# A change to a kernel

A Trainium2 kernel in raw Bass. Each change is traced through the code before it is run; then its result is given, and at the end why.

## The inputs

The reference program's inputs, by name, type and shape:

~~~text
x: float32 [64, 128, 128]
ctx_512: float32 [64, 77, 64]
L0_attn_W_in: float32 [512, 128]
L0_attn_b_in: float32 [512]
L0_attn_W_x: float32 [40, 256]
L0_attn_b_x: float32 [40]
L0_attn_W_dt: float32 [256, 8]
L0_attn_b_dt: float32 [256]
L0_attn_A_log: float32 [256, 16]
L0_attn_D: float32 [256]
L0_attn_W_out: float32 [128, 256]
L0_attn_b_out: float32 [128]
L0_xattn_ln1_g: float32 [128]
L0_xattn_ln1_b: float32 [128]
L0_xattn_ln2_g: float32 [128]
L0_xattn_ln2_b: float32 [128]
L0_xattn_a1_wq: float32 [16, 128, 32]
L0_xattn_a1_wk: float32 [16, 128, 32]
L0_xattn_a1_wv: float32 [16, 128, 32]
L0_xattn_a1_li1_w: float32 [512, 128]
L0_xattn_a1_li1_b: float32 [128]
L0_xattn_a1_lnx_g: float32 [128]
L0_xattn_a1_lnx_b: float32 [128]
L0_xattn_a1_lny_g: float32 [128]
L0_xattn_a1_lny_b: float32 [128]
L0_xattn_a1_ln3_g: float32 [128]
L0_xattn_a1_ln3_b: float32 [128]
L0_xattn_a1_li2_w: float32 [128, 512]
L0_xattn_a1_li2_b: float32 [512]
L0_xattn_a1_li3_w: float32 [512, 128]
L0_xattn_a1_li3_b: float32 [128]
L0_xattn_a2_wq: float32 [16, 128, 32]
L0_xattn_a2_wk: float32 [16, 64, 32]
L0_xattn_a2_wv: float32 [16, 64, 32]
L0_xattn_a2_li1_w: float32 [512, 128]
L0_xattn_a2_li1_b: float32 [128]
L0_xattn_a2_lnx_g: float32 [128]
L0_xattn_a2_lnx_b: float32 [128]
L0_xattn_a2_lny_g: float32 [64]
L0_xattn_a2_lny_b: float32 [64]
L0_xattn_a2_ln3_g: float32 [128]
L0_xattn_a2_ln3_b: float32 [128]
L0_xattn_a2_li2_w: float32 [128, 512]
L0_xattn_a2_li2_b: float32 [512]
L0_xattn_a2_li3_w: float32 [512, 128]
L0_xattn_a2_li3_b: float32 [128]
L0_ffn_W_r: float32 [128, 128]
L0_ffn_W_k: float32 [128, 128]
L0_ffn_W_v: float32 [128, 128]
L0_ffn_mu_r: float32 [128]
L0_ffn_mu_k: float32 [128]
L1_attn_q1_w: float32 [128, 128]
L1_attn_k1_w: float32 [128, 128]
L1_attn_k2_w: float32 [128, 128]
L1_attn_gw_w: float32 [1, 8]
L1_attn_sw_w: float32 [1, 8]
L1_attn_c_proj_w: float32 [128, 128]
L1_xattn_Wq: float32 [128, 128]
L1_xattn_bq: float32 [128]
L1_xattn_Wk: float32 [64, 128]
L1_xattn_bk: float32 [128]
L1_xattn_Wv: float32 [64, 128]
L1_xattn_bv: float32 [128]
L1_xattn_Wo: float32 [128, 128]
L1_xattn_bo: float32 [128]
L1_ffn_centroids: float32 [8, 128]
L1_ffn_gamma: float32 [8, 128]
L1_ffn_beta: float32 [8, 128]
L1_ffn_W1: float32 [8, 512, 128]
L1_ffn_b1: float32 [8, 512]
L1_ffn_W2: float32 [8, 128, 512]
L1_ffn_b2: float32 [8, 128]
~~~

## The kernel

This version passes the check below. Parts that the changes do not touch are left out, as marked.

~~~python
from contextlib import ExitStack
import numpy as np
import concourse.bass as bass
from concourse import mybir
F32 = mybir.dt.float32
BF16 = mybir.dt.bfloat16
I32 = mybir.dt.int32
U32 = mybir.dt.uint32
ALU = mybir.AluOpType
ACT = mybir.ActivationFunctionType
AX = mybir.AxisListType
T = 128
C = 128
P = 128
GROUP = 4
GT = GROUP * T
EPS = 1e-5
def needed(count):
    return not (isinstance(count, int) and count <= 0)
def bcast(ap, dim, n):
    shape = list(ap.shape)
    return ap.unsqueeze(dim).broadcast_to(shape[:dim] + [n] + shape[dim:])
# ... lines 23 to 33 left out
        self.stack, self.sems = ExitStack(), []
        return self
    def sb(self, name, shape, dt=F32):
        return self.stack.enter_context(self.nc.sbuf_tensor(f"{self.name}_{name}", shape, dt))
    def bank(self, name):
        return self.stack.enter_context(self.nc.psum_tensor(f"{self.name}_{name}", [P, 512], F32))
# ... lines 40 to 52 left out
        self.at, self.n, self.parts = {}, 0, []
    def add(self, name, a):
        a = np.asarray(a)
        assert a.ndim == 2 and a.shape[0] <= P
        self.at[name] = (self.n, a.shape)
        self.parts.append(a)
        self.n += a.shape[1]
    def packed(self):
        out = np.zeros((P, self.n), np.float32)
        for (at, shape), a in zip(self.at.values(), self.parts):
# ... lines 63 to 65 left out
        at, (rows, cols) = self.at[name]
# ... lines 67 to 82 left out
def ssm_phase(nc, env, name, wd, w):
    X, XB, XC, NG = env["X"], env["XB"], env["XC"], env["NG"]
# ... lines 85 to 88 left out
    PJ, N_ACT, DT, YS = 10, 9, 4, 2
# ... lines 90 to 92 left out
    with Phase(nc, name) as ph:
        wt = ph.sb("wt", [P, w.n])
        V = lambda k: w.view(wt, k)
        ident, w_in, b_in, w_x, b_x, w_xB, b_xB, w_dt, b_dt, a_log, d_skip, w_out, bor, block32 = (V(k) for k in (
            "ident", "w_in", "b_in", "w_x", "b_x", "w_xB", "b_xB", "w_dt", "b_dt", "a_log", "d_skip", "w_out", "bor",
            "block32"))
        RX = w_x.shape[1] // 2
        xT = ph.sb("xT", [P, 2, GT])
# ... lines 101 to 122 left out
        pj = [ph.bank(f"pj{i}") for i in range(2)]
# ... lines 124 to 131 left out
        mark = ph.sem("mark")
# ... lines 133 to 156 left out
        def run(eng, head, step, ahead=None):
# ... lines 158 to 208 left out
            def head(g, slot, p):
                at = g * N_ACT
                if p == 0:
                    pe.wait_ge(xT_in[slot], 8 * (g - slot) + 16)
                    for j in range(2):
                        if needed(at - 1 + j):
                            pe.wait_ge(proj_read, at - 1 + j)
                        pe.matmul(pj[j][:, :], w_in[:, j * P:(j + 1) * P], xT[:, slot, :]).then_inc(proj_mm, 1)
                if p == 1:
                    pe.wait_ge(proj_read, at + 2)
                    pe.matmul(pj[0][0:RX, :], w_x[:, 0:RX], xi[:, slot, 0, :], start=True, stop=False)
                    pe.matmul(pj[0][0:RX, :], w_x[:, RX:2 * RX], xi[:, slot, 1, :], start=False, stop=True)\
                        .then_inc(proj_mm, 1)
                    for c in range(4):
                        for j in range(2):
                            mm = pe.matmul(pj[1][:, c * N:(c + 1) * N], xi[:, slot, j, c * P:(c + 1) * P],
                                           w_xB[:, j * N:(j + 1) * N], start=(j == 0), stop=(j == 1))
                    mm.then_inc(proj_mm, 1)
                if p == 2:
                    pe.wait_ge(proj_read, at + 3)
                    for j in range(2):
                        if j == 1:
                            pe.wait_ge(Bt_ready, g + 1)
                        pe.matmul(pj[j][:, :], w_dt[32:32 + 8, j * P:(j + 1) * P], dbc[32:32 + 8, :]).then_inc(proj_mm, 1)
                if p == 5:
                    for j in range(2):
                        pe.wait_ge(proj_read, at + 4 + j)
                        if j == 0 and needed(g - 1):
                            pe.wait_ge(r_ready, g - 1)
                        pe.matmul(pj[j][:, :], w_in[:, (2 + j) * P:(3 + j) * P], xT[:, slot, :]).then_inc(proj_mm, 1)
                if p == 6:
                    pe.wait_ge(dx_ready, g + 1)
                    for j in range(2):
                        pe.wait_ge(proj_read, at + 6 + j)
                        for c in range(4):
                            mm = pe.transpose(pj[j][:, c * P:(c + 1) * P], dx[:, j, c * P:(c + 1) * P], ident)
                        mm.then_inc(proj_mm, 1)
# ... lines 246 to 287 left out
        def _(act):
# ... lines 289 to 345 left out
            def step(g, slot):
                for p in range(U):
# ... lines 348 to 352 left out
                    if p == 6 and there(g - 1):
                        act.wait_ge(pool_step, g * 4)
                        for b in range(GROUP):
                            o = act.activation(X[:, (g - 1) * GROUP + b, :], r[:, b, :], ACT.Identity, scale=rstd[:, b:b + 1],
                                               bias=shift[:, b:b + 1])
# ... lines 358 to 371 left out
            def head(g, slot, p):
                if p == 1:
                    dve.wait_ge(proj_mm, g * PJ + 4)
                    if needed(g * GROUP):
                        dve.wait_ge(diag_ready, g * GROUP)
                    dve.tensor_tensor(Bt[:, :], pj[1][:, 0:GROUP * N], b_xB, ALU.add).then_inc(Bt_ready, 1)
                if p == 4:
                    dve.wait_ge(dt_ready, g * DT + 3)
                    if needed((g - 1) * U - 1):
                        dve.wait_ge(dA_ready, (g - 1) * U)
                    dve.scalar_tensor_tensor(delta[:, slot].rearrange("p a t -> p (a t)"),
                                             dtr[:, :, :].rearrange("p a t -> p (a t)"), 0.0,
                                             spl[:, :, :].rearrange("p a t -> p (a t)"), ALU.max, ALU.add)\
                        .then_inc(dt_ready, 1)
# ... lines 386 to 426 left out
            def head(g, slot, p):
                if p in (3, 4):
                    pool.wait_ge(Bt_ready, g + 1)
                    if needed((g - 1) * U):
                        pool.wait_ge(dB_mm, (g - 1) * U)
                    for c in ((0, 1) if p == 3 else (2, 3)):
                        pool.tensor_tensor(diag(slot, c).rearrange("p q (k t) -> p (q k) t", k=4),
                                           bcast(Bt[:, c * N:(c + 1) * N], 2, 32), bcast(block32, 1, N), ALU.mult)\
                            .then_inc(diag_ready, 1)
                if p == 5:
                    pool.wait_ge(dt_ready, (g + 1) * DT)
                    if needed(g * PJ):
                        pool.wait_ge(proj_mm, g * PJ)
                    for j in range(2):
                        o = pool.tensor_tensor(by_chunk(dx[:, j, :]), chunked(delta[:, slot, j, :]),
                                               by_chunk(xi[:, slot, j, :]), ALU.mult)
                    o.then_inc(dx_ready, 1)
# ... lines 444 to 473 left out
def wide_attention_phase(nc, env, name, wd, w, kind):
    X, XB, XC, NG = env["X"], env["XB"], env["XC"], env["NG"]
    own = kind == "self"
    D = 32
    HD = 16 * D
    TK = T if own else env["S"]
    CK = C if own else env["CTX"]
    NT = HD // P
    N = NG * GROUP
    SCALE = float(D) ** -0.5
    with Phase(nc, name) as ph:
        wt = ph.sb("wt", [P, w.n])
        V = lambda k: w.view(wt, k)
        ident, wq, wk, wv, wo, bor, gx, bx, gy, by, sel = (V(k) for k in (
            "ident", "wq", "wk", "wv", "wo", "bor", "gx", "bx", "gy", "by", "sel"))
        bias_q, bias_k, bias_v = ph.sb("bias_q", [P, NT]), ph.sb("bias_k", [P, NT]), ph.sb("bias_v", [P, HD])
# ... lines 490 to 492 left out
        xin = ph.sb("xin", [P, GROUP, C])
        xT = ph.sb("xT", [P, GT])
        qT = ph.sb("qT", [P, 2, NT, GT])
        kT = ph.sb("kT", [P, 2, NT, GROUP * TK])
# ... lines 497 to 501 left out
        if own:
# ... lines 503 to 509 stand in the diff
        pT = ph.sb("pT", [P, 2, 4, GT])
        rinv = ph.sb("rinv", [P, GT])
        oT = ph.sb("oT", [P, NT, T])
# ... lines 513 to 519 stand in the diff
             "loaded", "bias_mm", "folded", "power_set", "s1_mm", "max_ready", "split_ready", "turn_mm",
             "nmT_ready", "s2_mm", "exp_ready", "mask_ready", "sum_mm", "ln_ready", "rinv_ready", "pv_mm",
             "oT_ready", "out_mm", "out_read", "vec", "pool_step", "x1_normed", "x1_ready", "xin_ready",
             "x1b_ready", "proj_mm", "by_act", "by_dve", "xc_ready"))
        ctx_in = [ph.sem(f"ctx_in{i}") for i in range(2)]
        mark = ph.sem("mark")
# ... lines 526 to 558 stand in the diff
            for g in range(1, NG + 1):
# ... lines 560 to 565 stand in the diff
                return None
            return n, (g if p >= lag else g - 1), (p - lag) % GROUP, slot if p >= lag else 1 - slot
        @block.sync
        def _(sp):
            sp.dma_start(wt[:, :], wd).then_inc(loaded, 16)
            if own:
                table, padding = env["sorted"], env["padding"]
                n = (table.shape[0] - P) // padding.shape[0]
                sp.dma_start(table[0:n * padding.shape[0], :].rearrange("(n a r) w -> n a (r w)", n=n, a=16),
                             bcast(padding.rearrange("(a r) w -> a (r w)", a=16), 0, n)).then_inc(padded, 16)
                sp.dma_start(table[n * padding.shape[0]:, :], padding[0:P, :]).then_inc(padded, 16)
                sp.wait_ge(padded, 32)
            if not own:
                def fetch(g, slot):
                    if needed((g - 1) * NJ):
                        sp.wait_ge(proj_mm, (g - 1) * NJ)
                    sp.dma_start(ctx_t[0:TK, slot], env["ctx"][:, bass.ds(g * GROUP, GROUP), :]).then_inc(ctx_in[slot], 16)
# ... lines 583 to 589 left out
        def _(pe):
# ... lines 591 to 631 stand in the diff
                        rows = slice(32 * r, 32 * r + 32)
                        mm = pe.matmul(sc[r][:, j * TK:(j + 1) * TK], qT[rows, s, j, b * T:(b + 1) * T],
                                       kT[rows, s, j, b * TK:(b + 1) * TK])
# ... lines 635 to 646 left out
            def step(g, slot, rng):
                for p in rng:
                    if now := lagged(g, p, 0, slot):
# ... lines 650 to 655 stand in the diff
                            pe.wait_ge(exp_ready, 4 * (n - 2))
# ... lines 657 to 666 left out
                    if now := lagged(g, p, 4, slot):
                        n, _, b, s = now
                        pe.wait_ge(oT_ready, n + 1)
                        for j in range(NT):
# ... lines 671 to 676 stand in the diff
                        n, _, b, s = now
                        pe.wait_ge(nmT_ready, n + 1)
                        if ahead := lagged(g, p, 0, slot):
                            pe.wait_ge(max_ready, 4 * (ahead[0] + 1))
# ... lines 681 to 686 stand in the diff
                        n, gv, b, s = now
# ... lines 688 to 709 left out
        def _(act):
# ... lines 711 to 713 left out
            def empty(g, slot, n):
# ... lines 715 to 736 stand in the diff
                if needed(n - 1):
# ... lines 738 to 740 left out
            def step(g, slot, rng):
                for p in rng:
                    if now := lagged(g, p, 1, slot):
                        n, _, b, s = now
                        act.wait_ge(turn_mm, n + 1)
# ... lines 746 to 756 stand in the diff
                        n, _, b, s = now
# ... lines 758 to 762 left out
                        act.activation(rinv[:, :], rinv[:, :], ACT.Exp, scale=-1.0).then_inc(rinv_ready, 1)
            run(act, head, step)
        @block.vector
        def _(dve):
# ... lines 767 to 771 left out
            dve.wait_ge(bias_mm, 1)
            dve.tensor_scalar(bias_q[:, :], pj[0][:, 0:NT], SCALE, None, ALU.mult).then_inc(folded, 1)
            dve.tensor_copy(bias_k[:, :], pj[0][:, NT:2 * NT]).then_inc(folded, 1)
            dve.tensor_copy(bias_v[:, :], pj[1][:, 0:HD]).then_inc(folded, 1)
            dve.tensor_scalar(wq, wq, gx, None, ALU.mult).then_inc(folded, 1)
            dve.tensor_scalar(wk, wk, gy, None, ALU.mult).then_inc(folded, 1)
            dve.tensor_scalar(wv, wv, gy, None, ALU.mult).then_inc(folded, 1)
            dve.wait_ge(folded, FOLDED)
            def empty(g, slot, n):
                what, i, e = jobs[n]
# ... lines 782 to 791 stand in the diff
                    row_stats(dve, lambda b: X[:, at(b), :], stats[:, 0], mv[:, 0], vec, g * VEC, mark)
# ... lines 793 to 796 left out
                if own and k == "stats":
                    dve.wait_ge(x1_ready, g + 1)
                    dve.sem_inc(mark, 1)
# ... lines 800 to 820 left out
            def head(g, slot, p, at):
                if p is None:
                    if own:
                        norms(0, 0, "x1 stats")
                        norms(0, 0, "x1")
                    norms(0, 0, "stats")
                    if own:
                        norms(1, 1, "x1 stats")
                        norms(1, 1, "x1")
                    norms(0, 0, "inputs")
                elif at == 0 and p < 2:
                    norms(g, slot, ("stats", "inputs")[p])
# ... lines 833 to 839 stand in the diff
                for r in range(4):
                    dve.tensor_reduce(nmax[:, r, :], sc[r][:, 0:4 * TK].rearrange("p (h t) -> p h t", h=4),
                                      AX.X, ALU.max, negate=True).then_inc(max_ready, 1)
            def step(g, slot, rng):
                for p in rng:
# ... lines 845 to 857 left out
                    if now := lagged(g, p, 4, slot):
                        n, gv, b, s = now
# ... lines 860 to 865 stand in the diff
                        n, _, b, s = now
# ... lines 867 to 869 left out
                        dve.tensor_copy(nsplit[:, :, 0:4], nmax[:, :, :]).then_inc(split_ready, 1)
# ... lines 871 to 876 stand in the diff
        @block.gpsimd
        def _(pool):
# ... lines 879 to 881 left out
            def norms(g, slot, k):
                gb = bass.ds(g * GROUP, GROUP)
                if k == "x1 stats":
                    pool.wait_ge(vec, g * VEC + 2 * GROUP)
                    pool.sem_inc(mark, 1)
# ... lines 887 to 912 left out
            def head(g, slot, p):
                if p is None:
                    if own:
                        norms(0, 0, "x1 stats")
                        norms(0, 0, "x1")
                    norms(0, 0, "stats")
                    if own:
                        norms(1, 1, "x1 stats")
                        norms(1, 1, "x1")
                    residual(0)
                elif p < 2:
                    if p == 0:
                        norms(g, slot, "stats")
                    if own and there(g, 1):
                        norms(g + 1, 1 - slot, ("x1 stats", "x1")[p])
                elif p == 2:
                    residual(g)
# ... lines 930 to 937 left out
            def step(g, slot, rng):
                for p in rng:
                    if there(g, 1):
                        head(g + 1, 1 - slot, p)
                    if now := lagged(g, p, 4, slot):
                        n, gv, b, s = now
# ... lines 944 to 949 left out
def narrow_attention_phase(nc, env, name, wd, w):
    X, NG = env["X"], env["NG"]
    TK, CK = env["S"], env["CTX"]
    D, H = 8, 16
    N = NG * GROUP
    SCALE = float(D) ** -0.5
    N_ACT = 6
    VEC = 2 * GROUP
    SET = 10
    with Phase(nc, name) as ph:
        wt = ph.sb("wt", [P, w.n])
        V = lambda k: w.view(wt, k)
        ident, wq, wk, wv, wo, sel, own_head = (V(k) for k in ("ident", "wq", "wk", "wv", "wo", "sel", "own_head"))
        scale_q, bias_q = ph.sb("scale_q", [P, 4]), ph.sb("bias_q", [P, 4])
# ... lines 964 to 966 left out
        ident16 = ph.sb("ident16", [P, P], BF16)
# ... lines 968 to 974 stand in the diff
        x1b = ph.sb("x1b", [P, 2, GROUP, C])
# ... lines 976 to 986 left out
# ... lines 987 to 993 stand in the diff
             "loaded", "bias_mm", "setup", "power_set", "s1_mm", "max_ready", "split_ready", "turn_mm",
             "nmT_ready", "s2_mm", "exp_ready", "sum_mm", "ln_ready", "rinv_ready", "pv_mm", "oT_ready", "out_mm",
             "out_read", "vec", "pool_step", "xin_ready", "x1b_ready", "proj_mm", "by_act", "v_ready", "x_out"))
# ... lines 997 to 1004 stand in the diff
# ... lines 1005 to 1023 left out
# ... lines 1024 to 1032 stand in the diff
            with sp.Fori(2, NG - 1, 2) as g:
# ... lines 1034 to 1036 left out
        def _(pe):
            pe.wait_ge(loaded, 16)
            pe.wait_ge(setup, 1)
            pe.matmul(pj[1][:, 0:C], bv128[:, :], wo).then_inc(bias_mm, 1)
            pe.wait_ge(setup, SET)
            def head(g, slot, what):
                if what == "x":
                    pe.wait_ge(xin_ready, g + 1)
                    if needed(g):
                        pe.wait_ge(by_act, g * N_ACT)
                    for b in range(GROUP):
                        mm = pe.transpose(pj[0][:, b * T:(b + 1) * T], xin[:, b, :], ident)
# ... lines 1049 to 1063 stand in the diff
                    if now := lagged(g, p, 0, slot):
                        n, _, b, s = now
                        if b == 0:
                            pe.wait_ge(by_act, (g + 1) * N_ACT)
# ... lines 1068 to 1110 left out
                    if now := lagged(g, p, 3, slot):
                        n, gv, b, s = now
# ... lines 1113 to 1117 left out
                        for j in range(4):
                            for r in range(4):
                                mm = pe.matmul(sb[32 * r:32 * r + 32, T:2 * T], ones[0:TK, j, :],
# ... lines 1121 to 1127 stand in the diff
                            for r in range(4):
# ... lines 1129 to 1133 left out
        def _(act):
            act.preload_act_table_set("natural_log_exp_and_others")
            act.wait_ge(loaded, 16)
# ... lines 1137 to 1154 stand in the diff
                        n, _, b, s = now
# ... lines 1156 to 1178 left out
        def _(dve):
# ... lines 1180 to 1186 left out
            dve.tensor_scalar(scale_q[:, :], own_head, SCALE, None, ALU.mult).then_inc(setup, 1)
            dve.wait_ge(setup, 7)
            for j in range(4):
                last = dve.memset(ones[:, j, D * j:D * j + D], 1.0)
            last.then_inc(setup, 1)
            dve.tensor_scalar(bias_q[:, :], scale_q[:, :], V("bq"), None, ALU.mult).then_inc(setup, 1)
            dve.wait_ge(bias_mm, 1)
# ... lines 1194 to 1205 stand in the diff
                        n, _, b, s = now
# ... lines 1207 to 1219 left out
                    if now := lagged(g, p, 4, slot):
                        n, gv, b, s = now
# ... lines 1222 to 1246 left out
        def _(pool):
            pool.memset(power[:, :], -0.5).then_inc(power_set, 1)
            pool.wait_ge(loaded, 16)
# ... lines 1250 to 1257 stand in the diff
                    copy_in(g)
            def step(g, slot, rng, more):
                for p in rng:
                    if p == 0 and closing(g):
                        pool.wait_ge(vec, (g - 1) * VEC)
                        pool.sem_inc(mark, 1)
# ... lines 1264 to 1273 left out
def mlp_phase(nc, env, name, wd, w, last):
    X, XB, XC, NG = env["X"], env["XB"], env["XC"], env["NG"]
    U = 2
    with Phase(nc, name) as ph:
        wt = ph.sb("wt", [P, w.n])
        V = lambda k: w.view(wt, k)
        ident, w2, b2, w3, b3r, g3, be3 = (V(k) for k in ("ident", "w2", "b2", "w3", "b3r", "g3", "be3"))
# ... lines 1281 to 1300 left out
        mark = ph.sem("mark")
# ... lines 1302 to 1420 left out
    X, NG = env["X"], env["NG"]
# ... lines 1422 to 1424 left out
        V = lambda k: w.view(wt, k)
        ident, wr, wr_prev, wk, wk_prev, wv, mu_r, mu_k = (V(k) for k in (
            "ident", "wr", "wr_prev", "wk", "wk_prev", "wv", "mu_r", "mu_k"))
        xc = ph.sb("xc", [P, U, GROUP, C])
        xT = ph.sb("xT", [P, U, GROUP, T + 1])
# ... lines 1430 to 1444 left out
        mark = ph.sem("mark")
# ... lines 1446 to 1546 left out
def linear_attention_phase(nc, env, name, wd, w):
    X, XC, NG = env["X"], env["XC"], env["NG"]
    H, D = 16, 8
    BIG = 40.0
    N = NG * GROUP
    BH = GROUP * H
    SETUP = 4
    VEC = 2 * GROUP
    PJ, N_ACT, N_DVE = 8, 16, 15
# ... lines 1556 to 1558 left out
        V = lambda k: w.view(wt, k)
        ident, wq, wk, wk2, gw, sw, wo, tri, tri0, up, own_head = (V(k) for k in (
            "ident", "wq", "wk", "wk2", "gw", "sw", "wo", "tri", "tri0", "up", "own_head"))
        neg = ph.sb("neg", [P, P])
        xc = ph.sb("xc", [P, GROUP, C])
        xT = ph.sb("xT", [P, GT])
        kT = ph.sb("kT", [P, GT])
# ... lines 1566 to 1568 left out
        qT = ph.sb("qT", [P, GT])
# ... lines 1570 to 1591 left out
        pj = [ph.bank(f"proj{i}") for i in range(2)]
# ... lines 1593 to 1598 left out
        mark = ph.sem("mark")
# ... lines 1600 to 1909 left out
            def head(g, slot, half):
                gb = bass.ds(g * GROUP, GROUP)
                if half == (0, 0):
                    if needed((g - 1) * PJ + 1):
                        pool.wait_ge(proj_mm, (g - 1) * PJ + 1)
                    if needed(g):
                        pool.wait_ge(vp_ready, g)
                    pool.sem_inc(mark, 1)
                    pool.tensor_copy(xc[:, :, :], X[:, gb, :]).then_inc(xc_ready, 1)
                if half == (2, 0):
                    if needed((g - 1) * GROUP):
                        pool.wait_ge(e_mm, (g - 1) * GROUP)
                    pool.wait_ge(xc_ready, g + 1)
                    pool.sem_inc(mark, 1)
                    pool.tensor_copy(vp[:, slot].rearrange("p b r (j c) -> p (b r) j c", j=4)[:, :, :, 0:D],
                                     xc[:, :, :].rearrange("p b (r j d) -> p (b r) j d", r=4, j=4)).then_inc(vp_ready, 1)
# ... lines 1926 to 1946 left out
def experts_phase(nc, env, name, wd, w, out):
    X, XB, NG, E = env["X"], env["XB"], env["NG"], env["E"]
# ... lines 1949 to 1961 left out
    with Phase(nc, name) as ph:
        wt = ph.sb("wt", [P, small])
        V = lambda k: w.view(wt, k)
        ident, cen, rank, tri0, k128, tile_no, row_no = (V(k) for k in (
            "ident", "cen", "rank", "tri0", "k128", "tile_no", "row_no"))
# ... lines 1967 to 2007 left out
        mark = ph.sem("mark")
        block = ph.block()
        xT = lambda s: XB[:, 4 * s:4 * s + 4, :].rearrange("p a t -> p (a t)")
# ... lines 2011 to 2015 left out
        flat = lambda ap: ap.rearrange("p b e -> p (b e)")
        PICK, PLACE, LIST = 7, 4, 9
# ... lines 2018 to 2285 left out
            def head(q):
                pool.wait_ge(vec_z, 2 + (q + 1) * 2 * GROUP)
                if q >= 2:
                    pool.wait_ge(z_ready, q - 1)
                inv(mvz[:, q % 2], rstdz[:, q % 2], pool_z, q, EPS)
# ... lines 2291 to 2314 left out
def decoder_kernel(nc, dram, weights, NB, S, CTX, E, out, phases=PHASES):
    ctx = ExitStack()
    with ctx:
        X, XB, XC = (ctx.enter_context(nc.sbuf_tensor(n, [P, NB, C], F32)) for n in ("X", "XB", "XC"))
        env = {"X": X, "XB": XB, "XC": XC, "NG": NB // GROUP, "S": S, "CTX": CTX, "E": E}
# ... lines 2320 to 2346 left out
def rows(v, times=1):
    return np.tile(np.asarray(v), (P, times))
# ... lines 2349 to 2351 left out
def lay_out_weights(i):
    f = {k: np.asarray(v) for k, v in i.items()}
    ident = np.eye(P, dtype=np.float32)
    at = np.arange(P)
# ... lines 2356 to 2377 left out
    w.add("block32", (at[:, None] % 32 == np.arange(32)[None, :]).astype(np.float32))
    for kind, k in (("self", "a1_"), ("cross", "a2_")):
        w = out[kind] = Weights()
        a = lambda n: f["L0_xattn_" + k + n]
# ... lines 2382 to 2394 stand in the diff
        if kind == "self":
# ... lines 2396 to 2434 left out
    w.add("up", (at[:, None] == at[None, :] + 1).astype(np.float32))
    w.add("own_head", (at[:, None] % 32 // 8 == np.arange(4)[None, :]).astype(np.float32))
    w = out["narrow"] = Weights()
# ... lines 2438 to 2445 stand in the diff
    w.add("bk", a("bk")[:, None])
    w.add("bv", a("bv")[:, None])
    w.add("own_head", (at[:, None] % 32 // 8 == np.arange(4)[None, :]).astype(np.float32))
# ... lines 2449 to 2451 left out
    E, F, _ = a("W1").shape
    NB = f["x"].shape[0]
    NF = F // P
# ... lines 2455 to 2465 left out
def prepare(nc, i, phases=PHASES):
    x, c, E = np.asarray(i["x"]), np.asarray(i["ctx_512"]), np.asarray(i["L1_ffn_gamma"]).shape[0]
    arrays = {
# ... lines 2469 to 2475 stand in the diff
    weights = lay_out_weights(i)
# ... lines 2477 to 2494 left out
~~~

## The check

Each version is built for the chip and then run in the instruction-level simulator with its race detector on. The run must end, and the outputs must be finite and agree with the reference within bounds. A version can fail by a data race, a semaphore race, a deadlock, NaN or inf, wrong values, a read of memory that it has not written, or a refusal by the build. The simulator fills memory that was never written with NaN and refuses most reads of bytes that still belong to an earlier tile. The race detector takes semaphore waits and drains, with what follows from them, as order. Queue order serves between TensorE's matmuls and transposes, except in the row-tile case below; on another engine it does not order a compute instruction's write after an earlier compute instruction's read, whatever the distance. It also counts as data races, when nothing orders them, two engines on one PSUM bank and 32-partition quadrant, reads included; two matmuls from different row tiles of one tiling mode into one bank and quadrant; and two Pool instructions in which different Q7 cores both read or both write the same 16 partitions, the cores being counted from each operand's start partition. A wait on an engine's compute instruction covers its earlier compute instructions. Most reads of SBUF or PSUM bytes last written under another tensor's name are refused, padding included.

## Change 1, to the kernel above

~~~diff
--- before.py
+++ after.py
@@ -503,7 +503,7 @@
             pm = ph.sb("pm", [P, 2, 4, GT])
         else:
             ctx_t = ph.sb("ctx_t", [P, 2, GROUP, CK])
-            cT = ph.sb("cT", [P, GROUP * TK])
+            cT = ph.sb("cT", [P, 2 * TK])
         nmax = ph.sb("nmax", [P, 4, 4])
         nsplit = ph.sb("nsplit", [P, 4, 32], BF16)
         nmT = ph.sb("nmT", [P, 2, T], BF16)
@@ -513,7 +513,8 @@
         sc = [ph.bank(f"scores{r}") for r in range(4)]
         ob = ph.bank("out")
         sb = ph.bank("sums")
-        pj = [ph.bank(f"proj{i}") for i in range(2)]
+        pair = ph.stack.enter_context(nc.psum_tensor(f"{name}_proj", [P, 2, 512], F32))
+        pj = [pair[:, i, :] for i in range(2)]
         (loaded, bias_mm, folded, power_set, s1_mm, max_ready, split_ready, turn_mm, nmT_ready, s2_mm, exp_ready,
          mask_ready, sum_mm, ln_ready, rinv_ready, pv_mm, oT_ready, out_mm, out_read, vec, pool_step, x1_normed,
          x1_ready, xin_ready, x1b_ready, proj_mm, by_act, by_dve, xc_ready) = (ph.sem(k) for k in (
@@ -526,33 +527,34 @@
         padded = ph.sem("padded")
         block = ph.block()
         FOLDED = 10
-        jobs = [("x", 0, "act")] + ([] if own else [("c", 0, "act")])
-        jobs += [("q", j, "act") for j in range(NT)] + [("k", j, "act") for j in range(NT)]
-        jobs += [("v", b, "dve") for b in range(GROUP)]
+        if own:
+            jobs = [("x", 0, "act")] + [("q", j, "act") for j in range(NT)] + [("k", j, "act") for j in range(NT)]
+            jobs += [("v", b, "dve") for b in range(GROUP)]
+            places = [(1, 1)] + [(2, 0)] * 3 + [(2, 1)] * 3 + [(3, 0)] * 3 + [(3, 1)] * 3
+        else:
+            jobs = [("x", 0, "act"), ("c", 0, "act")] + [("q", j, "act") for j in range(NT)]
+            jobs += [("k three", 0, "act"), ("k", NT - 1, "dve")] + [("v", b, "dve") for b in range(2)]
+            places = [(1, 1)] * 2 + [(2, 0)] * 2 + [(2, 1)] * 2 + [(3, 0), (3, 1), (4, 0), (4, 1)]
         NJ = len(jobs)
-        FIRST = NJ - 3 * NT
-        N_ACT = sum(e == "act" for *_, e in jobs)
-        N_DVE = NJ - N_ACT
+        outs = [3 if what == "k three" else 1 for what, *_ in jobs]
+        N_ACT = sum(n for n, (*_, e) in zip(outs, jobs) if e == "act")
+        N_DVE = sum(n for n, (*_, e) in zip(outs, jobs) if e == "dve")
+        K_DVE = N_DVE - 2
         VEC = 4 * GROUP
         POOL = 5 if own else 4
-        def place(n):
-            what, i, _ = jobs[n]
-            if what == "x":
-                return (1, 1)
-            if what == "c":
-                return (1, 1)
-            at = n - FIRST
-            order = [(2, 0)] * 3 + [(2, 1)] * 3 + [(3, 0)] * 3 + [(3, 1)] * 3
-            return order[at]
         def emptied(n, g):
             what, _, e = jobs[n]
-            k = sum(x == e for *_, x in jobs[:n]) + 1
+            k = sum(m for m, (*_, x) in zip(outs[:n + 1], jobs[:n + 1]) if x == e)
             return (by_act, g * N_ACT + k) if e == "act" else (by_dve, g * N_DVE + k)
         def bank_free(n, g):
             if n >= 2:
                 return emptied(n - 2, g)
             last = NJ - 1 if (NJ - 1) % 2 == n else NJ - 2
             return emptied(last, g - 1)
+        def half(h):
+            return slice(CK * h, CK * h + CK)
+        def k_cols(j):
+            return slice(2 * TK * (j % 3), 2 * TK * (j % 3) + 2 * TK)
         def run(eng, head, step):
             head(0, 0, None, None)
             step(0, 0, range(GROUP))
@@ -560,6 +562,8 @@
                 step(g, g % 2, range(GROUP))
         def there(g, ahead):
             return not isinstance(g, int) or g + ahead < NG
+        def late(g):
+            return 0 < g < NG
         def lagged(g, p, lag, slot):
             n = g * GROUP + (p - lag)
             if isinstance(n, int) and not 0 <= n < N:
@@ -591,41 +595,60 @@
             pe.wait_ge(loaded, 16)
             for j in range(NT):
                 pe.matmul(pj[0][:, j:j + 1], wq[:, j * P:(j + 1) * P], bx)
-                pe.matmul(pj[0][:, NT + j:NT + j + 1], wk[:, j * P:(j + 1) * P], by)
-            pe.matmul(pj[1][:, 0:HD], V("by128"), wv).then_inc(bias_mm, 1)
+                pe.matmul(pj[0][:, NT + j:NT + j + 1], wk[0:CK, j * P:(j + 1) * P], by)
+            pe.matmul(pj[1][:, 0:HD], V("by128"), wv[0:CK, :]).then_inc(bias_mm, 1)
             pe.wait_ge(folded, FOLDED)
-            def job(g, slot, n):
+            def job_own(g, slot, n):
                 what, i, _ = jobs[n]
                 bank = pj[n % 2]
                 free, count = bank_free(n, g)
                 if needed(count):
                     pe.wait_ge(free, count)
                 if what == "x":
-                    pe.wait_ge(xin_ready, g + 1 if own else 2 * g + 1)
+                    pe.wait_ge(xin_ready, g + 1)
                     for b in range(GROUP):
                         mm = pe.transpose(bank[:, b * T:(b + 1) * T], xin[:, b, :], ident)
-                elif what == "c":
-                    pe.wait_ge(xin_ready, 2 * g + 2)
-                    pe.sem_inc(mark, 1)
-                    for b in range(GROUP):
-                        mm = pe.transpose(bank[0:CK, b * TK:(b + 1) * TK], ctx_t[0:TK, slot, b, :], ident[0:TK, 0:TK])
                 elif what == "q":
                     if i == 0:
                         pe.wait_ge(*emptied(0, g))
                     mm = pe.matmul(bank[:, :], wq[:, i * P:(i + 1) * P], xT[:, :])
                 elif what == "k":
-                    if i == 0 and not own:
-                        pe.wait_ge(*emptied(1, g))
-                    src = xT[:, :] if own else cT[0:CK, :]
-                    mm = pe.matmul(bank[:, 0:GROUP * TK], wk[0:CK, i * P:(i + 1) * P], src)
+                    mm = pe.matmul(bank[:, :], wk[:, i * P:(i + 1) * P], xT[:, :])
                 else:
-                    src = xT[:, i * T:(i + 1) * T] if own else cT[0:CK, i * TK:(i + 1) * TK]
-                    mm = pe.matmul(bank[0:TK, 0:HD], src, wv[0:CK, :])
+                    mm = pe.matmul(bank[:, 0:HD], xT[:, i * T:(i + 1) * T], wv)
+                mm.then_inc(proj_mm, 1)
+            def job_context(g, slot, n):
+                what, i, _ = jobs[n]
+                if what == "x":
+                    pe.wait_ge(xin_ready, 2 * g + 1)
+                    if needed(g * N_DVE):
+                        pe.wait_ge(by_dve, g * N_DVE)
+                    for b in range(GROUP):
+                        mm = pe.transpose(pj[0][:, b * T:(b + 1) * T], xin[:, b, :], ident)
+                elif what == "c":
+                    pe.wait_ge(xin_ready, 2 * g + 2)
+                    pe.sem_inc(mark, 1)
+                    for h in range(2):
+                        mm = pe.transpose(pj[1][:, h * TK:(h + 1) * TK],
+                                          ctx_t[0:TK, slot, 2 * h:2 * h + 2, :].rearrange("t b c -> t (b c)"),
+                                          ident[0:TK, 0:TK])
+                elif what == "q":
+                    pe.wait_ge(*emptied(n - 2, g))
+                    mm = pe.matmul(pj[i % 2][:, :], wq[:, i * P:(i + 1) * P], xT[:, :])
+                elif what in ("k three", "k"):
+                    pe.wait_ge(*emptied(n - 1, g))
+                    for j in (range(NT - 1) if what == "k three" else (i,)):
+                        for h in range(2):
+                            mm = pe.matmul(pj[h][:, k_cols(j)], wk[half(h), j * P:(j + 1) * P], cT[half(h), :])
+                else:
+                    pe.wait_ge(*emptied(n - 1, g))
+                    for h in range(2):
+                        mm = pe.matmul(pj[h][0:TK, 0:HD], cT[half(h), i * TK:(i + 1) * TK], wv[half(h), :])
                 mm.then_inc(proj_mm, 1)
             def head(g, slot, p, at):
                 for n in range(NJ):
-                    if p is None or place(n) == (p, at):
-                        job(g, slot, n)
+                    if p is None or places[n] == (p, at):
+                        (job_own if own else job_context)(g, slot, n)
             def first_scores(n, b, s):
                 for j in range(NT):
                     for r in range(4):
@@ -650,6 +673,8 @@
                         n, _, b, s = now
                         if b == 0:
                             pe.wait_ge(by_act, (g + 1) * N_ACT)
+                            if not own:
+                                pe.wait_ge(by_dve, g * N_DVE + K_DVE)
                         if needed(4 * n):
                             pe.wait_ge(max_ready, 4 * n)
                         if needed(4 * (n - 2)):
@@ -671,6 +696,8 @@
                             mm = pe.matmul(ob[:, 0:C], oT[:, j, :], wo[:, j * C:(j + 1) * C],
                                            start=(j == 0), stop=(j == NT - 1))
                         mm.then_inc(out_mm, 1)
+                    if late(g):
+                        head(g, slot, p + GROUP, 0)
                     if there(g, 1):
                         head(g + 1, 1 - slot, p, 0)
                     if now := lagged(g, p, 2, slot):
@@ -681,6 +708,8 @@
                         elif needed(4 * n):
                             pe.wait_ge(exp_ready, 4 * n)
                         second_scores(n, b, s)
+                    if late(g):
+                        head(g, slot, p + GROUP, 1)
                     if there(g, 1):
                         head(g + 1, 1 - slot, p, 1)
                     if now := lagged(g, p, 3, slot):
@@ -715,22 +744,27 @@
                 what, i, e = jobs[n]
                 if e != "act":
                     return
-                bank = pj[n % 2]
                 act.wait_ge(proj_mm, g * NJ + n + 1)
                 if what == "x":
-                    op = act.activation(xT[:, :], bank[:, :], ACT.Identity)
+                    op = act.activation(xT[:, :], pj[0][:, :], ACT.Identity)
                 elif what == "c":
-                    op = act.activation(cT[0:CK, :], bank[0:CK, 0:GROUP * TK], ACT.Identity)
+                    op = act.activation(cT[:, :], pj[1][:, 0:2 * TK], ACT.Identity)
                 elif what == "q":
                     if i == 0 and needed((g - 1) * GROUP):
                         act.wait_ge(s2_mm, (g - 1) * GROUP)
-                    op = act.activation(qT[:, slot, i, :], bank[:, :], ACT.Identity, bias=bias_q[:, i:i + 1], scale=SCALE)
+                    op = act.activation(qT[:, slot, i, :], pj[n % 2][:, :], ACT.Identity, bias=bias_q[:, i:i + 1], scale=SCALE)
+                elif own:
+                    op = act.activation(kT[:, slot, i, :], pj[n % 2][:, :], ACT.Identity, bias=bias_k[:, i:i + 1])
                 else:
-                    op = act.activation(kT[:, slot, i, :], bank[:, 0:GROUP * TK], ACT.Identity, bias=bias_k[:, i:i + 1])
+                    for j in range(NT - 1):
+                        act.activation(kT[:, slot, j, :].rearrange("p (a h t) -> p h a t", a=2, h=2),
+                                       pair[:, :, k_cols(j)].rearrange("p h (a t) -> p h a t", a=2), ACT.Identity,
+                                       bias=bias_k[:, j:j + 1]).then_inc(by_act, 1)
+                    return
                 op.then_inc(by_act, 1)
             def head(g, slot, p, at):
                 for n in range(NJ):
-                    if p is None or place(n) == (p, at):
+                    if p is None or places[n] == (p, at):
                         empty(g, slot, n)
             def probabilities(n, b):
                 act.wait_ge(s2_mm, n + 1)
@@ -746,11 +780,15 @@
                         if needed(n - 1):
                             act.wait_ge(s2_mm, n - 1)
                         act.activation(nmT[:, b % 2, :], sb[:, 0:T], ACT.Copy).then_inc(nmT_ready, 1)
+                    if late(g):
+                        head(g, slot, p + GROUP, 0)
                     if there(g, 1):
                         head(g + 1, 1 - slot, p, 0)
                     if now := lagged(g, p, 2, slot):
                         n, _, b, s = now
                         probabilities(n, b)
+                    if late(g):
+                        head(g, slot, p + GROUP, 1)
                     if there(g, 1):
                         head(g + 1, 1 - slot, p, 1)
                     if now := lagged(g, p, 3, slot):
@@ -782,10 +820,19 @@
                 if e != "dve":
                     return
                 dve.wait_ge(proj_mm, g * NJ + n + 1)
+                if what == "k":
+                    dve.tensor_scalar(kT[:, slot, i, :].rearrange("p (a h t) -> p h a t", a=2, h=2),
+                                      pair[:, :, k_cols(i)].rearrange("p h (a t) -> p h a t", a=2),
+                                      bias_k[:, i:i + 1], None, ALU.add).then_inc(by_dve, 1)
+                    return
                 if i == 0 and needed((g - 1) * GROUP):
                     dve.wait_ge(pv_mm, (g - 1) * GROUP)
-                dve.tensor_tensor(v[0:TK, slot, i, :], pj[n % 2][0:TK, 0:HD], bias_v[0:TK, :], ALU.add)\
-                   .then_inc(by_dve, 1)
+                if own:
+                    op = dve.tensor_tensor(v[:, slot, i, :], pj[n % 2][:, 0:HD], bias_v[:, :], ALU.add)
+                else:
+                    op = dve.tensor_tensor(v[0:TK, slot, 2 * i:2 * i + 2, :], pair[0:TK, :, 0:HD],
+                                           bcast(bias_v[0:TK, :], 1, 2), ALU.add)
+                op.then_inc(by_dve, 1)
             def norms(g, slot, k):
                 at = lambda b: g * GROUP + b
                 if k == "x1 stats":
@@ -833,7 +880,7 @@
                     if own and there(g, 1):
                         norms(g + 1, 1 - slot, ("x1 stats", "x1")[p])
                 for n in range(NJ):
-                    if p is None or place(n) == (p, at):
+                    if p is None or places[n] == (p, at):
                         empty(g, slot, n)
             def maxima(n):
                 dve.wait_ge(s1_mm, n + 1)
@@ -860,6 +907,8 @@
                         dve.wait_ge(out_mm, n + 1)
                         dve.wait_ge(x1b_ready, gv + 1)
                         dve.tensor_tensor(XB[:, n, :], ob[:, 0:C], XB[:, n, :], ALU.add).then_inc(out_read, 1)
+                    if late(g):
+                        head(g, slot, p + GROUP, 0)
                     if there(g, 1):
                         head(g + 1, 1 - slot, p, 0)
                     if now := lagged(g, p, 0, slot):
@@ -871,6 +920,8 @@
                         dve.wait_ge(split_ready, 2 * n + 1)
                         dve.tensor_tensor(nsplit[:, :, 4:8], nmax[:, :, :], nsplit[:, :, 0:4], ALU.subtract)\
                             .then_inc(split_ready, 1)
+                    if late(g):
+                        head(g, slot, p + GROUP, 1)
                     if there(g, 1):
                         head(g + 1, 1 - slot, p, 1)
             run(dve, head, step)
@@ -968,7 +1019,7 @@
         ones = ph.sb("ones", [P, 4, 32])
         xin = ph.sb("xin", [P, GROUP, C])
         xT = ph.sb("xT", [P, GT])
-        cT = ph.sb("cT", [P, 2, GROUP * TK])
+        cT = ph.sb("cT", [P, 2, 2 * TK])
         qm = ph.sb("qm", [P, 2, 4, GT])
         kT = ph.sb("kT", [P, 2, GROUP * TK])
         v = ph.sb("v", [P, 2, GROUP, 4, 160])
@@ -987,7 +1038,8 @@
         sc = [ph.bank(f"scores{r}") for r in range(4)]
         ob = ph.bank("out")
         sb = ph.bank("sums")
-        pj = [ph.bank(f"proj{i}") for i in range(2)]
+        pair = ph.stack.enter_context(nc.psum_tensor(f"{name}_proj", [P, 2, 512], F32))
+        pj = [pair[:, i, :] for i in range(2)]
         (loaded, bias_mm, setup, power_set, s1_mm, max_ready, split_ready, turn_mm, nmT_ready, s2_mm, exp_ready,
          sum_mm, ln_ready, rinv_ready, pv_mm, oT_ready, out_mm, out_read, vec, pool_step, xin_ready, x1b_ready,
          proj_mm, by_act, v_ready, x_out) = (ph.sem(k) for k in (
@@ -997,8 +1049,12 @@
         ctx_in = [ph.sem(f"ctx_in{i}") for i in range(2)]
         mark = ph.sem("mark")
         block = ph.block()
-        JOBS = ("x", "q", "k", "v")
-        PLACE = {"x": (1, 1), "q": (2, 0), "k": (2, 1), "v": (3, 0)}
+        JOBS = ("x", "q", "kv")
+        NJ = len(JOBS)
+        PLACE = {"x": (1, 1), "q": (2, 0), "kv": (3, 0)}
+        VAL = 2 * TK
+        def half(h):
+            return slice(CK * h, CK * h + CK)
         def run(eng, head, step):
             for what in JOBS:
                 head(0, 0, what)
@@ -1024,9 +1080,9 @@
         def _(sp):
             sp.dma_start(wt[:, :], wd).then_inc(loaded, 16)
             def fetch(g, slot):
-                if needed((g - 1) * 4):
-                    sp.wait_ge(proj_mm, (g - 1) * 4)
-                sp.dma_start(cT[0:CK, slot], env["ctxT"][:, bass.ds(g * (GROUP * TK), GROUP * TK)])\
+                if needed((g - 1) * NJ):
+                    sp.wait_ge(proj_mm, (g - 1) * NJ)
+                sp.dma_start(cT[:, slot], env["ctxT"][:, bass.ds(g * (2 * TK), 2 * TK)])\
                     .then_inc(ctx_in[slot], 16)
             fetch(0, 0)
             fetch(1, 1)
@@ -1049,15 +1105,17 @@
                 elif what == "q":
                     pe.wait_ge(by_act, g * N_ACT + 1)
                     if needed(g):
-                        pe.wait_ge(v_ready, g)
+                        pe.wait_ge(v_ready, 2 * g)
                     mm = pe.matmul(pj[1][:, :], wq, xT[:, :])
-                elif what == "k":
+                else:
                     pe.wait_ge(ctx_in[slot], 8 * (g - slot) + 16)
-                    mm = pe.matmul(pj[0][:, 0:GROUP * TK], wk, cT[0:CK, slot])
-                else:
                     pe.wait_ge(by_act, g * N_ACT + 5)
-                    for b in range(GROUP):
-                        mm = pe.matmul(pj[1][0:TK, b * P:(b + 1) * P], cT[0:CK, slot, b * TK:(b + 1) * TK], wv)
+                    for h in range(2):
+                        mm = pe.matmul(pj[h][:, 0:VAL], wk[half(h), :], cT[half(h), slot, :])
+                    for a in range(2):
+                        for h in range(2):
+                            mm = pe.matmul(pj[h][0:TK, VAL + a * P:VAL + (a + 1) * P], cT[half(h), slot, a * TK:(a + 1) * TK],
+                                           wv[half(h), :])
                 mm.then_inc(proj_mm, 1)
             def step(g, slot, rng, more):
                 for p in rng:
@@ -1121,7 +1179,7 @@
                                                pT[0:TK, b % 2, r, j * T:(j + 1) * T], start=(j == 0), stop=(j == 3))
                         mm.then_inc(sum_mm, 1)
                         if b == 0:
-                            pe.wait_ge(v_ready, gv + 1)
+                            pe.wait_ge(v_ready, 2 * gv + 2)
                         if needed(n):
                             pe.wait_ge(out_read, n)
                         for j in range(4):
@@ -1137,18 +1195,20 @@
             act.wait_ge(setup, SET)
             def head(g, slot, what):
                 if what == "x":
-                    act.wait_ge(proj_mm, g * 4 + 1)
+                    act.wait_ge(proj_mm, g * NJ + 1)
                     act.activation(xT[:, :], pj[0][:, :], ACT.Identity).then_inc(by_act, 1)
                 elif what == "q":
-                    act.wait_ge(proj_mm, g * 4 + 2)
+                    act.wait_ge(proj_mm, g * NJ + 2)
                     if needed((g - 1) * GROUP):
                         act.wait_ge(s2_mm, (g - 1) * GROUP)
                     for j in range(4):
                         act.activation(qm[:, slot, j, :], pj[1][:, :], ACT.Identity, bias=bias_q[:, j:j + 1],
                                        scale=scale_q[:, j:j + 1]).then_inc(by_act, 1)
-                elif what == "k":
-                    act.wait_ge(proj_mm, g * 4 + 3)
-                    act.activation(kT[:, slot, :], pj[0][:, 0:GROUP * TK], ACT.Identity, bias=V("bk")).then_inc(by_act, 1)
+                else:
+                    act.wait_ge(proj_mm, g * NJ + 3)
+                    act.activation(kT[:, slot, :].rearrange("p (h n) -> p h n", h=2), pair[:, :, 0:VAL], ACT.Identity,
+                                   bias=V("bk"))\
+                        .then_inc(by_act, 1)
             def step(g, slot, rng, more):
                 for p in rng:
                     if now := lagged(g, p, 1, slot):
@@ -1194,12 +1254,15 @@
             dve.tensor_tensor(bias_o[:, :], pj[1][:, 0:C], V("bor")[:, 0:C], ALU.add).then_inc(setup, 1)
             dve.wait_ge(setup, SET)
             def head(g, slot, what):
-                if what == "v":
-                    dve.wait_ge(proj_mm, g * 4 + 4)
+                if what == "kv":
+                    dve.wait_ge(proj_mm, g * NJ + 3)
+                    dve.wait_ge(by_act, (g + 1) * N_ACT)
                     if needed((g - 1) * GROUP):
                         dve.wait_ge(pv_mm, (g - 1) * GROUP)
-                    dve.tensor_copy(v[0:TK, slot].rearrange("p b r (j c) -> p (b r) j c", j=4)[:, :, :, 0:D],
-                                    pj[1][0:TK, :].rearrange("p (n j d) -> p n j d", j=4, d=D)).then_inc(v_ready, 1)
+                    for h in range(2):
+                        dve.tensor_copy(v[0:TK, slot].rearrange("p b r (j c) -> p (b r) j c", j=4)[:, 8 * h:8 * h + 8, :, 0:D],
+                                        pj[h][0:TK, VAL:VAL + 2 * P].rearrange("p (n j d) -> p n j d", j=4, d=D))\
+                            .then_inc(v_ready, 1)
             def step(g, slot, rng, more):
                 for p in rng:
                     if now := lagged(g, p, 4, slot):
@@ -1250,8 +1313,8 @@
             pool.wait_ge(power_set, 1)
             pool.wait_ge(setup, SET)
             def copy_in(g):
-                if needed(4 * (g - 1) + 1):
-                    pool.wait_ge(proj_mm, 4 * (g - 1) + 1)
+                if needed(NJ * (g - 1) + 1):
+                    pool.wait_ge(proj_mm, NJ * (g - 1) + 1)
                 pool.tensor_copy(xin[:, :, :], X[:, bass.ds(g * GROUP, GROUP), :]).then_inc(xin_ready, 1)
             def head(g, slot, what):
                 if what == "x":
@@ -2382,13 +2445,14 @@
         flat = lambda m: m.transpose(1, 0, 2).reshape(m.shape[1], -1)
         w.add("ident", ident)
         w.add("wq", flat(a("wq")))
-        w.add("wk", flat(a("wk")))
-        w.add("wv", flat(a("wv")))
+        twice = (lambda m: m) if kind == "self" else (lambda m: np.concatenate([m, m]))
+        w.add("wk", twice(flat(a("wk"))))
+        w.add("wv", twice(flat(a("wv"))))
         w.add("wo", tiles(a("li1_w")))
         w.add("bor", rows(a("li1_b")))
         w.add("gx", a("lnx_g")[:, None])
         w.add("bx", a("lnx_b")[:, None])
-        w.add("gy", a("lny_g")[:, None])
+        w.add("gy", twice(a("lny_g")[:, None]))
         w.add("by", a("lny_b")[:, None])
         w.add("by128", np.repeat(a("lny_b")[:, None], P, axis=1))
         w.add("sel", ((at[:, None] % 32 < 8) & (at[:, None] % 4 == np.arange(4)[None, :])).astype(np.float32))
@@ -2438,8 +2502,8 @@
     a = lambda k: f["L1_xattn_" + k]
     w.add("ident", ident)
     w.add("wq", a("Wq"))
-    w.add("wk", a("Wk"))
-    w.add("wv", a("Wv"))
+    w.add("wk", np.tile(a("Wk"), (2, 1)))
+    w.add("wv", np.tile(a("Wv"), (2, 1)))
     w.add("wo", a("Wo"))
     w.add("bor", rows(a("bo"), GROUP))
     w.add("bq", a("bq")[:, None])
@@ -2469,7 +2533,7 @@
         "x": x,
         "xT": np.ascontiguousarray(x.transpose(2, 0, 1)).reshape(C, -1),
         "ctx": c,
-        "ctxT": np.ascontiguousarray(c.transpose(2, 0, 1)).reshape(c.shape[2], -1),
+        "ctxT": np.ascontiguousarray(c.reshape(-1, 2, 2, *c.shape[1:]).transpose(1, 4, 0, 2, 3)).reshape(2 * c.shape[2], -1),
         "padding": np.zeros((x.shape[0] * P // 8, C + 2), np.float32),
     }
     arrays["padding"][:, C + 1] = 1.0e6 + np.arange(x.shape[0] * P // 8)
~~~

### Trace

1. The diff, hunk by hunk.
- Wide: `cT` shrinks to `[P, 2*TK]`. The two proj banks become one tensor `pair`, with `pj[i]` as its slices.
- Wide `jobs`, `places`, `outs`, `N_ACT`, `N_DVE`, `K_DVE`, `emptied`; new `half`, `k_cols`, `late`.
- Wide PE: `job_own`, `job_context`, `late` heads, a `by_dve` wait before the first scores.
- Wide ACT: "c" fills 128 partitions; "k three" makes three two-bank reads. Wide DVE: "k", and v by pairs.
- Narrow: `cT [P,2,2*TK]`, `pair`, `JOBS` = x, q, kv, `NJ` = 3. `v_ready` counts 2 per group.
- Host: `wk`, `wv`, `gy` doubled for cross; narrow `wk`, `wv` tiled; `ctxT` regrouped.

2. Space and shapes. SBUF shrinks, and weights were already packed to 128 rows. `CK` must be 64 for `half(1)` to end at 128; take TK = 64. PSUM: 4 + 1 + 1 + 2 = 8 banks, and all accesses go through the name `pair`.

3. Own path. Jobs are 1+4+4+4 = 13 and places 1+12 = 13, in the old order. `outs` are all 1, so `emptied` counts as before. Matmul columns `bank[:, :]` equal the old 512. Nothing moved here.

4. Context counts. Jobs: x0, c1, q2–5, k three 6, k 7, v 8 and 9; NJ = 10, and `places` has 2+2+2+4 = 10. N_ACT = 1+1+4+3 = 9, N_DVE = 3, K_DVE = 1. `emptied(6,g)` is by_act 9g+9; `emptied(7,g)` is by_dve 3g+1. These match the increments: three in the k loop, one per DVE job.

5. Do the data land on the right batch? "c" transposes `[64, (b c)=128]` into `pj[1][:, h*64:]`, so partition half h' and column block a hold batch 2a+h'. K writes `pj[h]` with columns (a t), and the destination `(a h t)` puts batch 2a+h at its own place. V job i writes batch 2i+h into `pj[h]`, read into `v[..., 2i:2i+2]`. Values agree. The bias fold uses `wk[0:CK]` with the 64-row `by`, before gy is multiplied in; doubled `gy` covers 128 rows.

6. Row tiles. K and v matmuls with h=0 use rows 0–63 and bank 0; h=1 uses rows 64–127 and bank 1. Among these K and v matmuls, two row tiles never share a bank. Each matmul stands alone, so a `first_mm` clear, which the Trainium skill says clears bits and not data, harms nothing.

7. Wide bank reuse. q n=2 waits x (bank 0), n=3 waits c (bank 1), n=4 and 5 wait n−2. k three waits `emptied(5)`, covering both banks; k waits 9g+9; v0 waits 3g+1; v1 waits 3g+2. Next x waits `by_dve, g * N_DVE`, so v1's two-bank read is over before x or c writes. All banks are closed on PE's side.

8. Are the late jobs in order? Group 0 runs all ten in `head(0, 0, None, None)`, and `late(0)` is false. Group 1: jobs 0–7 in step 0, jobs 8 and 9 in step 1 at p=0 (4,0 and 4,1), before x of group 2 at p=1. At g=NG, `late` is false. So `proj_mm` counts run g*10+1..g*10+10 in order. PV for group g starts at p=3 of step g, after v1; its wait line is left out.

9. kT by DVE: is it read or overwritten wrongly? First scores wait by_dve 3g+1. The overwrite waits proj_mm g*10+8, which lies after the second scores of group g−2 in PE's queue. v0 waits `pv_mm, (g - 1) * GROUP`. These waits cover both directions.

10. Wide deadlock at p=0 of step g: DVE v0 needs PE v0, which needs only by_dve 3g+1 from the previous step. PE's second scores need this trip's maxima, which DVE runs before v0. PE v1 needs DVE v0. At p=3, DVE k follows maxima and needs ACT's k three, which stands before `probabilities`. No cycle is formed.

11. Operand rules. ACT and DVE read two banks in one instruction, with at most four dimensions; the Trainium skill says that trn2 can read multiple PSUM banks with one instruction. DVE v has one PSUM and one SBUF input. Legal.

12. Narrow layout. `transpose(1, 4, 0, 2, 3)` gives partition (h c), column (g a t), batch 2h+a. kT's `(h n)` gives (2h+a)*64+t. v rows `8*h:8*h+8` are batches 2h and 2h+1; the source is 128..383, 8 groups of 32. `fetch` takes 128 columns at g*128 and waits (g−1)*3, so group g−2's kv is done. Counts N_ACT = 1+4+1 = 6.

13. Narrow banks. kv waits by_act 6g+5; q has waited `v_ready, 2 * g`. ACT reads k, then DVE waits `(g + 1) * N_ACT` before reading v, so the two do not collide.

14. Does x of g+1 overwrite pj[0] under DVE's v copy? Its printed waits are xin_ready and `by_act, g * N_ACT`, which is the same event that releases DVE. q's v_ready wait comes later, and PV's at p=3 is later than x at (1,1). So no direct wait covers it. However, x runs in step g at p=1, after first scores of n=4g+1. Those rewrite the score banks that DVE's maxima of n=4g read, so the passing base must already make PE wait for that maxima. DVE issues it after v of group g (placed at step g−1, p=3), and a wait covers earlier DVE instructions. The exact narrow line is left out, but the bank rule demands it, so the order follows indirectly.

15. Narrow deadlock: DVE kv at (3,0) now waits ACT's k. ACT's nmT at p=3 needs maxima of p=2, already made. If ACT's head stood after its lag-2 exponentials a cycle could arise; those lines are left out, and the wide phase puts the head before them. Nothing printed shows a cycle.

16. Weighing. No fault follows from the printed lines. The riskiest access is narrow x writing `pj[0]` while DVE may still read V there; PE's wait on maxima for the score banks orders it. In the wide phase the added `pe.wait_ge(by_dve, g * N_DVE)` closes the same question. The forecast is a pass, with a data race in the narrow phase as the main doubt.

Verdict before the run: it passes the check (chance of passing: 79 in 100).

### Result

The version passed the check. It also gave the right result on a Trainium2 chip.

## Why change 1 passed

A near version failed with a data race:

~~~text
PsumBankConflict: PSUM bank conflict (core 0): Activation READ(cross_proj) and the earlier PE WRITE(cross_proj) both use PSUM bank 6, partitions 0-31, and nothing orders them: the earlier instruction is PE instruction #8453 and engine Activation is only synchronized with PE instructions through #8450.
Prior Instruction I-13401 :  PE Matmult out=[dt.float32@cross_proj_set+308:[[1024, 128], [1, 154]]] in=[dt.float32@cross_cT_set:[[154, 64], [1, 154]], dt.float32@cross_wt_set+896:[[2440, 64], [1, 128]]] start_tensor_calc=True stop_tensor_calc=True tile_size=(64, 128) tile_position=(0, 0) 
[cut]
~~~

From that version to this one (the hunks that bear on the fault; one other is left out):

~~~diff
--- before.py
+++ after.py
@@ -534,9 +534,10 @@
         else:
             jobs = [("x", 0, "act"), ("c", 0, "act")] + [("q", j, "act") for j in range(NT)]
-            jobs += [("k", j, "act") for j in range(NT - 1)] + [("k", NT - 1, "dve")] + [("v", b, "dve") for b in range(2)]
-            places = [(1, 1)] * 2 + [(2, 0)] * 2 + [(2, 1)] * 2 + [(3, 0)] * 3 + [(3, 1), (4, 0), (4, 1)]
+            jobs += [("k three", 0, "act"), ("k", NT - 1, "dve")] + [("v", b, "dve") for b in range(2)]
+            places = [(1, 1)] * 2 + [(2, 0)] * 2 + [(2, 1)] * 2 + [(3, 0), (3, 1), (4, 0), (4, 1)]
         NJ = len(jobs)
-        N_ACT = sum(e == "act" for *_, e in jobs)
-        N_DVE = NJ - N_ACT
+        outs = [3 if what == "k three" else 1 for what, *_ in jobs]
+        N_ACT = sum(n for n, (*_, e) in zip(outs, jobs) if e == "act")
+        N_DVE = sum(n for n, (*_, e) in zip(outs, jobs) if e == "dve")
         K_DVE = N_DVE - 2
         VEC = 4 * GROUP
@@ -544,5 +545,5 @@
         def emptied(n, g):
             what, _, e = jobs[n]
-            k = sum(x == e for *_, x in jobs[:n]) + 1
+            k = sum(m for m, (*_, x) in zip(outs[:n + 1], jobs[:n + 1]) if x == e)
             return (by_act, g * N_ACT + k) if e == "act" else (by_dve, g * N_DVE + k)
         def bank_free(n, g):
@@ -635,15 +636,11 @@
                     pe.wait_ge(*emptied(n - 2, g))
                     mm = pe.matmul(pj[i % 2][:, :], wq[:, i * P:(i + 1) * P], xT[:, :])
-                elif what == "k":
-                    if i == 0:
-                        pe.wait_ge(*emptied(n - 1, g))
-                    if i == 3:
-                        pe.wait_ge(*emptied(n - 3, g))
-                    for h in range(2):
-                        mm = pe.matmul(pj[h][:, k_cols(i)], wk[half(h), i * P:(i + 1) * P], cT[half(h), :])
+                elif what in ("k three", "k"):
+                    pe.wait_ge(*emptied(n - 1, g))
+                    for j in (range(NT - 1) if what == "k three" else (i,)):
+                        for h in range(2):
+                            mm = pe.matmul(pj[h][:, k_cols(j)], wk[half(h), j * P:(j + 1) * P], cT[half(h), :])
                 else:
                     pe.wait_ge(*emptied(n - 1, g))
-                    if i == 0:
-                        pe.wait_ge(*emptied(n - 2, g))
                     for h in range(2):
                         mm = pe.matmul(pj[h][0:TK, 0:HD], cT[half(h), i * TK:(i + 1) * TK], wv[half(h), :])
@@ -760,7 +757,9 @@
                     op = act.activation(kT[:, slot, i, :], pj[n % 2][:, :], ACT.Identity, bias=bias_k[:, i:i + 1])
                 else:
-                    op = act.activation(kT[:, slot, i, :].rearrange("p (a h t) -> p h a t", a=2, h=2),
-                                        pair[:, :, k_cols(i)].rearrange("p h (a t) -> p h a t", a=2), ACT.Identity,
-                                        bias=bias_k[:, i:i + 1])
+                    for j in range(NT - 1):
+                        act.activation(kT[:, slot, j, :].rearrange("p (a h t) -> p h a t", a=2, h=2),
+                                       pair[:, :, k_cols(j)].rearrange("p h (a t) -> p h a t", a=2), ACT.Identity,
+                                       bias=bias_k[:, j:j + 1]).then_inc(by_act, 1)
+                    return
                 op.then_inc(by_act, 1)
             def head(g, slot, p, at):
~~~

The tightest place is the wide context `k` projection, where three K blocks share one bank per half and ACT reads both banks of `pair` at once. In the near version each block was its own job with its own `proj_mm` count. `if i == 0:` and `if i == 3:` were the only waits, so PE ran on into the second and third blocks while ACT read the first.

The message names such a write: `cross_proj_set+308`, 154 columns wide. Hence 2*TK is 154, TK is 77 and 308 is the third block's start. ACT was synchronized only through #8450 while the write is #8453. Two matmuls per block make #8450 likely the first block's last, with the read likely that block's.

Disjoint columns do not help. By the Trainium skill's PSUM page and the message, two engines on one bank and quadrant must be ordered.

Here `for j in (range(NT - 1) if what == "k three" else (i,)):` issues all six matmuls before the single `mm.then_inc(proj_mm, 1)`. ACT's `act.wait_ge(proj_mm, g * NJ + n + 1)` therefore covers them all. In the other direction, `pe.wait_ge(*emptied(n - 1, g))` holds the fourth block until `by_act` reaches 9g+9, after three ACT increments that `outs` counts. Reuse of columns 0 to 153 is thereby safe.

The trace in hindsight. The forecast was right. Steps 4 and 7 carry half the reason: counts 9 and 3, and `k` waiting for 9g+9. No step asked whether PE could still write a later K block while ACT reads the first; the single `proj_mm` increment answers that.

Step 2's "take TK = 64" is false: TK is 77. Step 5's "h*64" should be h*77, and its "[64, (b c)=128]" has 77 rows. Step 12's "(2h+a)*64+t" should be (2h+a)*77+t, "128 columns at g*128" is 154 at g*154, and "128..383" is 154..409.

Steps 14 and 15 rested on left-out narrow lines; the pass settles both doubts for this version.

To carry over. When several small projections are packed into one PSUM bank and drained by another engine, check that the drain's wait covers the last matmul into that bank, not only the one whose columns it reads, and that the next write waits for the last drain.
